# A change to a kernel

A Trainium2 kernel in raw Bass. Each change is traced through the code before it is run; then its result is given, and at the end why.

## The inputs

From the reference program:

~~~python
kernel_name = 'mk_xattn_ffn_d1_seqx_r4_a789c2'
~~~

The reference program's inputs, by name, type and shape:

~~~text
x: float32 [4, 512, 256]
ctx_1024: float32 [4, 512, 256]
L0_xattn_Wq: float32 [256, 256]
L0_xattn_bq: float32 [256]
L0_xattn_Wo: float32 [256, 256]
L0_xattn_bo: float32 [256]
L0_ffn_gate_w: float32 [8, 256]
L0_ffn_gate_b: float32 [8]
L0_ffn_w1: float32 [8, 256, 352]
L0_ffn_b1: float32 [8, 352]
L0_ffn_w3: float32 [8, 256, 352]
L0_ffn_b3: float32 [8, 352]
L0_ffn_w2: float32 [8, 352, 256]
L0_ffn_b2: float32 [8, 256]
L0_ffn_sw1: float32 [256, 352]
L0_ffn_sb1: float32 [352]
L0_ffn_sw3: float32 [256, 352]
L0_ffn_sb3: float32 [352]
L0_ffn_sw2: float32 [352, 256]
L0_ffn_sb2: float32 [256]
~~~

## The kernel

This version passes the check below. Parts that the changes do not touch are left out, as marked.

~~~python
from contextlib import ExitStack
import concourse.bass as bass
from concourse import mybir
ALU = mybir.AluOpType
ACT = mybir.ActivationFunctionType
AX_X = mybir.AxisListType.X
F32 = mybir.dt.float32
BF16 = mybir.dt.bfloat16
I32 = mybir.dt.int32
# ... lines 10 to 15 stand in the diff
    T = B * S
    NT = T // P
    TB = S // P
    DK = 16
    H = D // DK
    GH = 4
    NG = H // GH
    KC = D // P
    E, _, F = w1.shape
    FC = -(-F // P)
    FL = F - (FC - 1) * P
    MAX_BLOCKS = (T * TOP_K + E * (P - 1)) // P
    REG = T + P
    SPARE = E * REG
    SPARE_BLOCKS = MAX_BLOCKS - T * TOP_K // P
    assert S == 512 and D == 256 and H == 16 and FL % 32 == 0 and FL < P
    SCALE = float(DK) ** -0.5
    x_v = x.rearrange("b (j p) d -> b p j d", p=P)
    ctx_v = ctx_in.rearrange("b (j p) d -> b p j d", p=P)
    out_v = out.rearrange("b (j p) d -> (b j) p d", p=P)
    q_dram = nc.dram_tensor("q_parts", (B, 3 * NG, DK, GH * S), BF16).ap()
    k_dram = nc.dram_tensor("k_parts", (B, 3 * NG, DK, GH * S), BF16).ap()
    xs_dram = nc.dram_tensor("slot_rows", (SPARE + SPARE_BLOCKS * P, D), F32).ap()
    os_dram = nc.dram_tensor("block_results", (MAX_BLOCKS * P, D), F32).ap()
    with ExitStack() as stack:
        def sb(name, shape, dt=F32):
            return stack.enter_context(nc.sbuf_tensor(name, shape, dt))
        def sem(name):
            return stack.enter_context(nc.semaphore(name))
        xres = sb("xres", [P, NT, D])
        xn = sb("xn", [P, NT, D])
        wq_sb = sb("wq_sb", [P, KC, D])
        bq_sb = sb("bq_sb", [P, KC])
        bqs_sb = sb("bqs_sb", [P, KC])
# ... lines 50 to 62 stand in the diff
        rsum = sb("rsum", [P, S // 32])
        nmax = sb("nmax", [P, 2, GH * TB])
        mparts = sb("mparts", [P, 2, GH * TB], BF16)
        mT = sb("mT", [2 * GH * TB, P], BF16)
        sw13_sb = sb("sw13_sb", [P, KC, 2 * F])
        sw2_sb = sb("sw2_sb", [P, FC, D])
        sb13_sb = sb("sb13_sb", [P, FC, 2])
        gw_sb = sb("gw_sb", [P, KC, E])
        gb_sb = sb("gb_sb", [P, E])
        W13_N, W2_N, B13_N = E * KC * 2 * F, E * FC * D, E * 2 * F
        QK_N, V_N, PR_N, VG_N = NG * GH * S // 2, NT * D, 8 * S, 2 * TB * GH * 32
        arena = sb("arena", [P, max(W13_N + W2_N + B13_N, 2 * QK_N + V_N + PR_N + VG_N)])
# ... lines 75 to 80 stand in the diff
        o += PR_N
        v_grp = arena[:, o:o + VG_N].rearrange("p (r j h d) -> p r j h d", r=2, j=TB, h=GH)
        w13_sb = arena[:, 0:W13_N].rearrange("p (e k f) -> p e k f", e=E, k=KC)
        w2_sb = arena[:, W13_N:W13_N + W2_N].rearrange("p (e c d) -> p e c d", e=E, c=FC)
        b13_sb = arena[:, W13_N + W2_N:W13_N + W2_N + B13_N].rearrange("p (e f) -> p e f", e=E)
        PB = [("cst", 2 * TB * D), ("xT", KC * S), ("cT", KC * S), ("kf", KC * S), ("qf", KC * S),
              ("qparts", 3 * KC * S // 2), ("kparts", 3 * KC * S // 2)]
        FB = [("x2T", KC * T), ("sa", 2 * S), ("sz", 2 * S), ("shT", FC * S),
              ("xb", 2 * D), ("eo", 2 * D)]
        EB = [("xbT", 2 * D), ("ez", 2 * F), ("eh", 2 * F), ("ehT", 2 * FC * P)]
        assert sum(n for _, n in EB) <= KC * (T - S)
        work = sb("work", [P, max(sum(n for _, n in PB), sum(n for _, n in FB))])
        def carve(parts):
            at, got = 0, {}
            for name, n in parts:
                got[name] = work[:, at:at + n]
                at += n
            return got
        pb, fb, eb = carve(PB), carve(FB), carve(EB)
        cst = pb["cst"].rearrange("p (r j d) -> p r j d", r=2, j=TB)
        xT = pb["xT"].rearrange("p (k s) -> p k s", k=KC)
        cT = pb["cT"].rearrange("p (k s) -> p k s", k=KC)
        kf = pb["kf"].rearrange("p (k s) -> p k s", k=KC)
        qf = pb["qf"].rearrange("p (k s) -> p k s", k=KC)
        qparts = pb["qparts"].bitcast(BF16).rearrange("p (t k s) -> p t k s", t=3, k=KC)
        kparts = pb["kparts"].bitcast(BF16).rearrange("p (t k s) -> p t k s", t=3, k=KC)
# ... lines 107 to 153 left out
        ps = stack.enter_context(nc.psum_tensor("ps", [P, 8, 512], F32))
# ... lines 155 to 162 left out
        s_x = [sem(f"s_x{b}") for b in range(B)]
        s_c = [sem(f"s_c{r}") for r in range(2)]
        s_dve = sem("s_dve")
        s_act = sem("s_act")
        s_pool = sem("s_pool")
        s_ln = sem("s_ln")
        s_var = sem("s_var")
        s_y0 = sem("s_y0")
        s_xn = sem("s_xn")
        s_cTp = sem("s_cTp")
        s_xTp = sem("s_xTp")
        s_cT = sem("s_cT")
        s_xT = sem("s_xT")
        s_kp = sem("s_kp")
        s_qp = sem("s_qp")
        s_kf = sem("s_kf")
# ... lines 179 to 184 stand in the diff
        s_qd = sem("s_qd")
        s_st = [sem(f"s_st{g}") for g in range(NG)]
        s_mrow = [sem(f"s_mrow{g}") for g in range(NG)]
        s_ones = sem("s_ones")
        s_rp = sem("s_rp")
        s_rc = sem("s_rc")
        s_mp = sem("s_mp")
        s_mT = sem("s_mT")
        s_s2 = sem("s_s2")
        s_exp = sem("s_exp")
        s_pv = sem("s_pv")
        s_pvc = sem("s_pvc")
        s_vg = sem("s_vg")
        s_norm = sem("s_norm")
        s_gTp = sem("s_gTp")
        s_gT = sem("s_gT")
# ... lines 201 to 234 left out
        def loop(eng, lo, hi, body):
            with eng.Fori(lo, hi) as i:
                body(i)
# ... lines 238 to 241 left out
        SR = 7 * DK
# ... lines 243 to 257 left out
        def kinds(b, g):
            first, last = isinstance(b, int) and b == 0, isinstance(b, int) and b == B - 1
            return not first, not (last and g >= NG - 2), not (last and g == NG - 1)
        def batch_units(b):
            at, offs = 0, []
            for g in range(NG):
                offs.append(at)
                at += len(step_units(g, *kinds(b, g)))
            return offs, at
# ... lines 267 to 271 left out
        def _(sp):
# ... lines 273 to 275 left out
            def load(b, r, n):
                if n:
                    sp.wait_ge(s_cTp, 2 * (b - 1))
                sp.dma_start(cst[:, r, :, :], ctx_v[b]).then_inc(s_c[r], 16)
            sp.sem_inc(s_kd, 16)
# ... lines 281 to 283 left out
            for b in range(B):
                if b < 2:
                    load(b, b, 0)
                sp.dma_start(xres[:, TB * b:TB * b + TB, :], x_v[b]).then_inc(s_x[b], 16)
# ... lines 288 to 304 left out
            def parts_out(b, par, r):
                for ready, parts, dram, s in ((s_ks, kparts, k_dram, s_kd), (s_qs, qparts, q_dram, s_qd)):
# ... lines 307 to 309 left out
            def stacks(b, g):
                qd, kd = (dram[b].rearrange("(t g) d s -> g t d s", g=NG)[g] for dram in (q_dram, k_dram))
                for part in range(2):
                    rows = slice(3 * DK * part, 3 * DK * (part + 1))
                    sp.dma_start(q_st[rows, g, :, :].rearrange("p h s -> p (h s)"),
                                 qd[part:part + 1].to_broadcast([3, DK, GH * S])).then_inc(s_st[g], 16)
                    sp.dma_start(k_st[rows, g, :, :].rearrange("p h s -> p (h s)"), kd).then_inc(s_st[g], 16)
                rows = slice(6 * DK, 7 * DK)
                sp.dma_start(q_st[rows, g, :, :].rearrange("p h s -> p (h s)"), qd[2]).then_inc(s_st[g], 16)
                sp.dma_start(k_st[rows, g, :, :].rearrange("p h s -> p (h s)"), kd[0]).then_inc(s_st[g], 16)
            parts_out(0, 0, 0)
            load(2, 0, 1)
            sp.wait_ge(s_ones, 3)
            sp.wait_ge(s_kd, 32)
# ... lines 324 to 330 left out
            sp.wait_ge(s_kd, 16 * (B + 1))
# ... lines 332 to 338 left out
            def steps(b):
                _, _, _ = kinds(b, 0)
                last = isinstance(b, int) and b == B - 1
                for g in range(NG):
                    i = NG * b + g
                    if not (last and g == NG - 1):
                        mrow(b if g < NG - 1 else b + 1, (g + 1) % NG, i + 1)
                    if not last:
# ... lines 347 to 349 left out
            loop(sp, 1, B - 1, steps)
# ... lines 351 to 368 left out
            def rows_in(n, par, at):
                sp.wait_ge(s_xbp, n + 1)
                sp.dma_start(xb[:, par, :], xs_dram[bass.ds(at, P), :]).then_inc(s_xb[par], 16)
# ... lines 372 to 390 left out
            for j in range(NT):
                sp.wait_ge(s_fin, j + 1)
                sp.dma_start(out_v[j], xres[:, j, :]).then_inc(s_out, 16)
            sp.wait_ge(s_out, 16 * NT)
        @block.gpsimd
        def _(pool):
            chain = [0]
            def link(ins):
                chain[0] += 1
                ins.then_inc(s_pool, 1)
                pool.wait_ge(s_pool, chain[0])
# ... lines 402 to 404 left out
            link(pool.memset(ident[:, :], 0.0))
            link(pool.memset(ident_b[:, :], 0.0))
            link(pool.memset(tri[:, :], 1.0))
            for m in (ident, ident_b):
                pool.affine_select(out=m[:, :], in_=m[:, :], compare_op=ALU.not_equal, fill=1.0, base=0,
                                   pattern=[[-1, P]], channel_multiplier=1).then_inc(s_const, 1)
            pool.affine_select(out=tri[:, :], in_=tri[:, :], compare_op=ALU.is_gt, fill=0.0, base=0,
                               pattern=[[1, P]], channel_multiplier=-1).then_inc(s_const, 1)
            pool.memset(ones_b[:, :], 1.0).then_inc(s_const, 1)
            pool.iota(iota_e[:, :], [[1, E]], base=-E, channel_multiplier=0,
                      allow_small_or_imprecise_dtypes=True).then_inc(s_const, 1)
            pool.iota(iota_n[:, :], [[1, MAX_BLOCKS]], base=0, channel_multiplier=0,
                      allow_small_or_imprecise_dtypes=True).then_inc(s_const, 1)
            pool.iota(iota_c[:, :], [[P, NT]], base=0, channel_multiplier=0,
                      allow_small_or_imprecise_dtypes=True).then_inc(s_const, 1)
            pool.iota(iota_r[:, :], [[REG, E]], base=0, channel_multiplier=0,
                      allow_small_or_imprecise_dtypes=True).then_inc(s_const, 1)
            link(pool.memset(tB[:, :, :], 0.0))
# ... lines 423 to 438 stand in the diff
            def v_group(b, g):
                i = NG * b + g
                if i >= 2:
                    pool.wait_ge(s_pv, TB * (i - 1) + 2)
                pool.tensor_copy(v_grp[:, g % 2, :, :, 0:DK],
                                 v_all[:, TB * b:TB * b + TB, g, :, :].rearrange("p j d h -> p j h d")).then_inc(s_vg, 1)
            pool.wait_ge(s_v, 2 + 2 * B)
            for i in range(NG * B):
                v_group(i // NG, i % NG)
            for part, tiles in enumerate(((0, NT - TB), (NT - TB, NT))):
                pool.wait_ge(s_slots, part + 1)
                for j in range(*tiles):
                    for k in range(TOP_K):
                        pool.indirect_dma_start(
                            out=xs_dram, out_offset=bass.IndirectOffsetOnAxis(ap=slot[:, k, j:j + 1], axis=0),
                            in_=xn[:, j, :], in_offset=None).then_inc(s_scat, 16)
            pool.wait_ge(s_place, 1)
            pool.wait_ge(s_os[0], 16 * ((MAX_BLOCKS + 1) // 2) + 16)
            pool.wait_ge(s_os[1], 16 * (MAX_BLOCKS // 2) + 16)
            for j in range(NT):
                if j >= 4:
                    pool.wait_ge(s_fin, j - 3)
                for k in range(TOP_K):
                    pool.indirect_dma_start(
                        out=gath[:, j % 4, k, :], out_offset=None, in_=os_dram,
                        in_offset=bass.IndirectOffsetOnAxis(ap=place[:, k, j:j + 1], axis=0)).then_inc(s_g[j % 4], 16)
        @block.scalar
        def _(act):
            for s, n in ((s_cT, 2), (s_xT, 2), (s_kf, 2), (s_qf, 2), (s_exp, 2), (s_gT, 2),
                         (s_xbe, 1), (s_h, 2), (s_hT, 1)):
# ... lines 469 to 502 stand in the diff
                    for q in range(2):
                        act.wait_ge(s_s2, 2 * TB * i + 2 * t + q + 1)
                        r = 4 * (t % 2) + 2 * q
                        act.activation(probs[:, r:r + 2, :], ps[:, BS2 + 2 * q:BS2 + 2 * q + 2, :],
                                       ACT.Exp).then_inc(s_exp, 1)
            act.wait_ge(s_v, 2 + 2 * B)
            for i in range(NG):
                exps(i)
            def exps_and_guess(b):
# ... lines 512 to 518 stand in the diff
                    act.wait_ge(s_gTp, 2 * b + c + 1)
                    act.activation(x2T[:, b, c, :], ps[:, bank + c, :], ACT.Copy).then_inc(s_gT, 1)
            def exp_logits(part, lo, hi):
                act.wait_ge(s_lsh, part + 1)
                act.activation(lex[:, lo:hi, :], lsh[:, lo:hi, :], ACT.Exp).then_inc(s_lex, 1)
            def sh_first(b, c):
                rows = P if c < FC - 1 else FL
                act.wait_ge(s_up1, FC * b + c + 1)
                act.activation(sh_a[0:rows, c % 2, :], ps[0:rows, 2 * (c % 2), :], ACT.Identity,
                               bias=sb13_sb[0:rows, c, 0:1]).then_inc(s_a1, 1)
            def sh_silu(b, c):
                rows = P if c < FC - 1 else FL
                act.wait_ge(s_z1, FC * b + c + 1)
                if c == 0:
                    act.wait_ge(s_dn1, 4 * b + 4)
                act.activation(sh_hT[0:rows, c, :], sh_z[0:rows, c % 2, :], ACT.Silu).then_inc(s_h1, 1)
            def shared(b):
                sh_first(b, 0)
                sh_first(b, 1)
                sh_silu(b, 0)
                sh_first(b, 2)
                sh_silu(b, 1)
# ... lines 541 to 547 stand in the diff
            sh_first(0, 0)
            x2T_evac(B - 1, 4)
            sh_first(0, 1)
            sh_silu(0, 0)
            sh_first(0, 2)
            sh_silu(0, 1)
            sh_silu(0, 2)
            exp_logits(1, NT - TB, NT)
            for b in range(1, B - 1):
                shared(b)
            def x_evac(n, par):
                act.wait_ge(s_xbp, n + 3)
                act.wait_ge(s_up, n + 1)
                act.activation(xbT[:, par, :, :], ps[:, 0, 0:D].rearrange("p (k s) -> p k s", k=KC),
                               ACT.Copy).then_inc(s_xbe, 1)
            def h_make(n, par):
# ... lines 564 to 573 left out
            x_evac(1, 1)
            h_make(0, 0)
            def blocks(n, par, r):
                h_evac(n, par)
                x_evac(n + 2, par)
                h_make(n + 1, 1 - par)
            NP = (MAX_BLOCKS - 2) // 2 * 2
            pairs(act, NP, blocks)
            for n in range(NP, MAX_BLOCKS):
                h_evac(n, n % 2)
                if n + 2 < MAX_BLOCKS:
                    x_evac(n + 2, n % 2)
                if n + 1 < MAX_BLOCKS:
                    h_make(n + 1, 1 - n % 2)
            shared(B - 1)
        @block.vector
# ... lines 590 to 639 stand in the diff
                                    ps[:, 2 + half, :]).then_inc(s_v, 1)
                c0 = 3 * b
                dve.wait_ge(s_qf, 2 * b + 4)
                dve.wait_ge(s_qd, 16 * (b + 1))
# ... lines 644 to 649 stand in the diff
                dve.tensor_tensor(qparts[:, 2, :, :], qf[:, :, :], qparts[:, 1, :, :], ALU.subtract).then_inc(s_qs, 1)
            loop(dve, 0, B, project)
            at[0] += 3 * B
            STEP = GH * TB + 1 + 3
            A0 = at[0]
            def scores_tile(n, bank, u, par):
                dve.wait_ge(s_rp, n + 1)
                dve.tensor_reduce(nmax[:, par, u:u + 1], ps[:, BR + bank, :], AX_X, ALU.max, negate=True).then_inc(s_rc, 1)
            def max_parts(n, par, last_unit, c0):
                dve.wait_ge(s_rc, 3 + last_unit + 1)
                dve.wait_ge(s_rp, last_unit + 1)
                dve.tensor_copy(mparts[:, 0, :], nmax[:, par, :]).then_inc(s_dve, 1)
                dve.wait_ge(s_dve, c0 + 1)
                dve.tensor_tensor(mparts[:, 1, :], nmax[:, par, :], mparts[:, 0, :], ALU.subtract).then_inc(s_mp, 1)
            def max_rows(n, bank, after):
                dve.wait_ge(s_rp, n + 1)
# ... lines 666 to 671 left out
            def outputs_rsum(i, c0):
                dve.wait_ge(s_pvc, i + 2)
                dve.reciprocal(rsum[:, :], tA[:, :, DK]).then_inc(s_dve, 1)
            def outputs_scale(i, c0):
                dve.wait_ge(s_dve, c0 + 1)
                dve.tensor_tensor(tB[:, :, 0:DK], tA[:, :, 0:DK],
                                  rsum[:, :].rearrange("p (a b) -> p a b", b=1).to_broadcast([P, S // 32, DK]),
                                  ALU.mult).then_inc(s_dve, 1)
            def outputs_back(i, g, c0):
                dve.wait_ge(s_dve, c0 + 2)
                dve.transpose(aT[:, g, :], tB[:, :, :].rearrange("p a b -> p (a b)")).then_inc(s_norm, 1)
            def normalise(i, g, c0):
                outputs_copy(i)
                outputs_rsum(i, c0)
                outputs_scale(i, c0)
                outputs_back(i, g, c0)
            def x_one(n, bank, tile, k):
                dve.wait_ge(s_rp, n + 1)
                dve.tensor_tensor(xres[:, tile, :], ps[:, BR + bank, 0:D], xres[:, tile, :], ALU.add).then_inc(s_rc, 1)
# ... lines 691 to 703 left out
            def steps(b):
                offs, total = batch_units(b)
                rb = ring_base(b)
                for g in range(NG):
                    i = NG * b + g
                    with_wo, with_s1, with_m = kinds(b, g)
                    units = step_units(g, with_wo, with_s1, with_m)
                    c0 = A1 + 3 * i - 2 if with_m else A1 + 3 * i - 3
                    first_step = isinstance(i, int) and i == 0
                    if not first_step and not with_s1:
                        normalise(i - 1, (g - 1) % NG, c0)
                    for k, (kind, u) in enumerate(units):
                        n = rb + offs[g] + k
                        bank = bank_of(b, offs[g] + k)
                        if kind == "s1":
                            if u == 0:
                                dve.wait_ge(s_mp, i + 1)
# ... lines 721 to 727 stand in the diff
                            if u == 5 and not first_step:
                                outputs_rsum(i - 1, c0)
                            if u == 6 and not first_step:
                                outputs_scale(i - 1, c0)
                            if u == 7 and not first_step:
# ... lines 733 to 747 stand in the diff
                            dve.sem_inc(s_rc, 1)
# ... lines 749 to 756 stand in the diff
            steps(0)
            loop(dve, 1, B - 1, steps)
            steps(B - 1)
            normalise(NG * B - 1, NG - 1, A1 + 3 * (NG * B) - 4)
            for j in range(TB):
# ... lines 762 to 768 stand in the diff
                dve.tensor_copy(lg[:, TB * lo:TB * hi, :],
                                ps[:, bank, 0:TB * E * (hi - lo)].rearrange("p (j e) -> p j e", e=E)).then_inc(s_gl, 1)
            def sh_product(b, c):
                n = FC * b + c
                rows = P if c < FC - 1 else FL
                dve.wait_ge(s_a1, n + 1)
                if n >= 2:
                    dve.wait_ge(s_h1, n - 1)
                dve.scalar_tensor_tensor(sh_z[0:rows, c % 2, :], ps[0:rows, 2 * (c % 2) + 1, :],
                                         sb13_sb[0:rows, c, 1:2], sh_a[0:rows, c % 2, :],
                                         ALU.add, ALU.mult).then_inc(s_z1, 1)
            def sh_add(b, half):
                tile = TB * b + 2 * half
                dve.wait_ge(s_dn1, 4 * b + 2 * half + 6)
                dve.tensor_tensor(xres[:, tile:tile + 2, :],
                                  ps[:, 6 + half, :].rearrange("p (j d) -> p j d", j=2),
                                  xres[:, tile:tile + 2, :], ALU.add).then_inc(s_y1, 1)
            def link(ins):
                c[0] += 1
                ins.then_inc(s_dve, 1)
# ... lines 789 to 793 left out
            def choose(part, lo, hi):
                n, js = hi - lo, slice(lo, hi)
                link(dve.reduce_max(rt1[:, js], lg[:, js, :], axis=AX_X))
                dve.tensor_tensor(lsh[:, js, :], lg[:, js, :], over_e(rt1[:, js], n), ALU.subtract).then_inc(s_lsh, 1)
                dve.wait_ge(s_lex, part + 1)
                link(dve.reduce_sum(rt1[:, js], lex[:, js, :], axis=AX_X))
                link(dve.reciprocal(rt2[:, js], rt1[:, js]))
                link(dve.tensor_tensor(sco[:, js, :], lex[:, js, :], over_e(rt2[:, js], n), ALU.mult))
                link(dve.tensor_tensor(bia[:, js, :], sco[:, js, :], over_j(gb_sb[:, :], n), ALU.add))
                for k in range(TOP_K):
                    link(dve.reduce_max(rt1[:, js], bia[:, js, :], axis=AX_X))
                    link(dve.tensor_tensor(cand[:, js, :], bia[:, js, :], over_e(rt1[:, js], n), ALU.is_equal))
                    link(dve.tensor_tensor(cand[:, js, :], cand[:, js, :], over_j(iota_e[:, :], n), ALU.mult))
                    link(dve.tensor_reduce(rt2[:, js], cand[:, js, :], AX_X, ALU.min))
                    link(dve.tensor_tensor(oneh[:, k, js, :], over_j(iota_e[:, :], n), over_e(rt2[:, js], n), ALU.is_equal))
                    if k + 1 < TOP_K:
                        link(dve.scalar_tensor_tensor(bia[:, js, :], oneh[:, k, js, :], -3.0e38, bia[:, js, :],
                                                      ALU.mult, ALU.add))
                dve.tensor_tensor(selb[:, js, :], oneh[:, 0, js, :], oneh[:, 1, js, :], ALU.add).then_inc(s_sel, 1)
            def weights(lo, hi):
                js = slice(lo, hi)
                for k in range(TOP_K):
                    link(dve.tensor_tensor(cand[:, js, :], sco[:, js, :], oneh[:, k, js, :], ALU.mult))
                    link(dve.reduce_sum(rw[:, k, js], cand[:, js, :], axis=AX_X))
            def places():
                link(dve.scalar_tensor_tensor(shift[:, :], bend[:, 0:E], float(P), iota_r[:, :], ALU.mult, ALU.subtract))
                link(dve.tensor_tensor(cand[:, :, :], cnt[:, 0, :, :], cum[:, 0:NT, :], ALU.add))
                link(dve.tensor_tensor(cand[:, :, :], cand[:, :, :], over_j(shift[:, :], NT), ALU.add))
                for k in range(TOP_K):
                    link(dve.tensor_tensor(lsh[:, :, :], cand[:, :, :], oneh[:, k, :, :], ALU.mult))
                    link(dve.reduce_sum(slotf[:, k, :], lsh[:, :, :], axis=AX_X))
                dve.tensor_copy(place[:, :, :], slotf[:, :, :]).then_inc(s_place, 1)
            def take_counts(part, lo, hi):
                dve.wait_ge(s_cnt, part + 1)
                n = hi - lo
                dve.tensor_copy(cnt[:, :, lo:hi, :], ps[:, 7, 0:2 * n * E].rearrange(
                    "p (a j e) -> p a j e", a=2, j=n)).then_inc(s_cntc, 1)
                dve.wait_ge(s_cntc, part + 1)
            def slots(lo, hi):
                js = slice(lo, hi)
                for j in range(lo, hi):
                    link(dve.tensor_tensor(cum[:, j + 1, :], cnt[:, 1, j, :], cum[:, j, :], ALU.add))
                link(dve.tensor_tensor(cand[:, js, :], cnt[:, 0, js, :], cum[:, js, :], ALU.add))
                for k in range(TOP_K):
                    link(dve.tensor_tensor(lsh[:, js, :], cand[:, js, :], oneh[:, k, js, :], ALU.mult))
                    link(dve.reduce_sum(slotf[:, k, js], lsh[:, js, :], axis=AX_X))
                dve.tensor_copy(slot[:, :, js], slotf[:, :, js]).then_inc(s_slots, 1)
            def block_table():
                dve.tensor_copy(fill[:, :], cum[:, NT, :]).then_inc(s_fill, 1)
                link(dve.tensor_tensor(total[:, :], cum[:, NT, :], cum[:, 0, :], ALU.subtract))
# ... lines 844 to 847 left out
                link(dve.tensor_scalar(skip[:, :], nblk[:, :], -float(P), float(REG), ALU.mult, ALU.add))
                for e in range(E):
                    link(dve.tensor_tensor(bend[:, e + 1:e + 2], bend[:, e:e + 1], nblk[:, e:e + 1], ALU.add))
# ... lines 851 to 857 left out
                link(dve.tensor_tensor(cmpn[:, :, :], cmpn[:, :, :],
                                       skip[:, :].rearrange("p (a e) -> p a e", a=1).to_broadcast([P, MAX_BLOCKS, E]),
                                       ALU.mult))
                link(dve.reduce_sum(rowf[:, :], cmpn[:, :, :], axis=AX_X))
                link(dve.scalar_tensor_tensor(rowf[:, :], iota_n[:, :], float(P), rowf[:, :], ALU.mult, ALU.add))
# ... lines 863 to 900 left out
            def blocks(n, par):
# ... lines 902 to 905 left out
                dve.tensor_tensor(e_a[:, :], ps[:, 1 + 2 * par, 0:F], b13_sb[:, ex, 0:F], ALU.add).then_inc(s_dve, 1)
                dve.wait_ge(s_up, n + 3)
                dve.tensor_tensor(e_c[:, :], ps[:, 2 + 2 * par, 0:F], b13_sb[:, ex, F:2 * F], ALU.add).then_inc(s_upc, 1)
# ... lines 909 to 911 left out
                dve.tensor_tensor(e_z[:, par, :], e_a[:, :], e_c[:, :], ALU.mult).then_inc(s_z, 1)
# ... lines 913 to 927 left out
            def combine(j):
                dve.wait_ge(s_g[j % 4], 32 * (j // 4) + 32)
                dve.scalar_tensor_tensor(xres[:, j, :], gath[:, j % 4, 0, :], rw[:, 0, j:j + 1], xres[:, j, :],
                                         ALU.mult, ALU.add).then_inc(s_dve, 1)
                dve.wait_ge(s_dve, A4 + j + 1)
                dve.scalar_tensor_tensor(xres[:, j, :], gath[:, j % 4, 1, :], rw[:, 1, j:j + 1], xres[:, j, :],
                                         ALU.mult, ALU.add).then_inc(s_fin, 1)
            between = {0: [lambda: sh_product(B - 1, 0)], 1: [lambda: sh_product(B - 1, 1)],
                       2: [lambda: sh_product(B - 1, 2)], 6: [lambda: sh_add(B - 1, 0), lambda: sh_add(B - 1, 1)]}
            for j in range(NT):
                if j == NT - TB:
                    dve.wait_ge(s_y1, 1 + 2 * B)
                for step in between.get(j, []):
                    step()
                combine(j)
        @block.tensor
        def _(pe):
            for s, n in ((s_kp, 2), (s_qp, 2), (s_vp, 2), (s_pv, 2), (s_dn1, 4), (s_xbp, 2),
                         (s_up, 2), (s_hp, 2), (s_o, 2)):
                pe.sem_inc(s, n)
# ... lines 948 to 965 stand in the diff
                    for k in range(KC):
                        ins = pe.matmul(ps[:, 6 + c, :], wq_sb[:, k, P * c:P * c + P], cT[:, k, :],
                                        start=(k == 0), stop=(k == KC - 1))
                    ins.then_inc(s_kp, 1)
                pe.wait_ge(s_xT, 2 * b + 4)
                pe.wait_ge(s_qf, 2 * b + 2)
                for c in range(KC):
                    for k in range(KC):
                        ins = pe.matmul(ps[:, 4 + c, :], wq_sb[:, k, P * c:P * c + P], xT[:, k, :],
                                        start=(k == 0), stop=(k == KC - 1))
                    ins.then_inc(s_qp, 1)
                pe.wait_ge(s_kf, 2 * b + 4)
                for j in range(TB):
                    for c in range(KC):
                        ins = pe.transpose(ps[:, 2 + j // 2, D * (j % 2) + P * c:D * (j % 2) + P * c + P],
                                           kf[:, c, P * j:P * j + P], ident[:, :])
                    if j % 2:
                        ins.then_inc(s_vp, 1)
            def xn_tile(b, j, c):
                return xn[:, TB * b + j, P * c:P * c + P]
            for b in range(B):
                project(b, b % 2, b // 2)
            pe.wait_ge(s_v, 2 + 2 * B)
            pe.wait_ge(s_qf, 2 + 2 * B)
            pe.wait_ge(s_ones, 3)
            def scores_for_max(n, bank, slot_, u):
                j, c = u // TB, u % TB
                pe.wait_ge(s_rc, n + 1)
                pe.matmul(ps[:, BR + bank, :], q_st[0:SR, slot_, j, P * c:P * c + P], k_st[0:SR, slot_, j, :],
# ... lines 995 to 1000 left out
            def out_projection(n, bank, j):
                pe.wait_ge(s_rc, n + 1)
                for g in range(NG):
                    ins = pe.matmul(ps[:, BR + bank, 0:D], aT[:, g, P * j:P * j + P], wo_sb[:, g, :],
                                    start=(g == 0), stop=(g == NG - 1))
                ins.then_inc(s_rp, 1)
            def weighted_sum(i, g, t):
# ... lines 1008 to 1011 left out
                for j in range(GH):
                    ins = pe.matmul(ps[32 * j:32 * j + 32, BPV, :], v_grp[:, g % 2, t, j, :],
                                    probs[:, 4 * (t % 2) + j, :], start=(t == 0), stop=(t == TB - 1))
                ins.then_inc(s_pv, 1)
# ... lines 1016 to 1022 left out
            def steps(b):
                offs, total = batch_units(b)
                rb = ring_base(b)
                for g in range(NG):
# ... lines 1027 to 1033 left out
                    for t in range(TB):
                        for q in range(2):
                            pe.wait_ge(s_exp, 2 * TB * i + 2 * t + q + 1)
                            for j in (2 * q, 2 * q + 1):
                                ins = pe.matmul(ps[:, BS2 + j, :], k_st[0:SR + 2, g, j, P * t:P * t + P],
                                                q_st[0:SR + 2, g, j, :], start=True, stop=True)
                            ins.then_inc(s_s2, 1)
# ... lines 1041 to 1058 left out
            loop(pe, 1, B - 1, steps)
# ... lines 1060 to 1063 left out
            def router_transpose(b, bank):
                pe.wait_ge(s_xn, B + b + 1)
                pe.wait_ge(s_gT, 2 * b + 2)
                for c in range(KC):
                    for j in range(TB):
                        ins = pe.transpose(ps[:, bank + c, P * j:P * j + P], xn_tile(b, j, c), ident[:, :])
                    ins.then_inc(s_gTp, 1)
            def router_product(b, bank):
                pe.wait_ge(s_gT, 2 * b + 4)
                for j in range(TB):
                    at = E * (TB * b + j if b < B - 1 else j)
                    for k in range(KC):
                        ins = pe.matmul(ps[:, bank, at:at + E], x2T[:, b, k, P * j:P * j + P], gw_sb[:, k, :],
                                        start=(k == 0), stop=(k == KC - 1))
                ins.then_inc(s_gp, 1)
            def counts(part, lo, hi):
                pe.wait_ge(s_sel, part + 1)
                pe.wait_ge(s_y1, 2 * part + 1)
                sel = selb[:, lo:hi, :].rearrange("p j e -> p (j e)")
                n = (hi - lo) * E
                pe.matmul(ps[:, 7, 0:n], tri[:, :], sel, start=True, stop=True)
                pe.matmul(ps[:, 7, n:2 * n], ones_b[:, :], sel, start=True, stop=True).then_inc(s_cnt, 1)
            def sh_up(b, c):
# ... lines 1087 to 1090 left out
                for half in range(2):
                    for k in range(KC):
                        ins = pe.matmul(ps[0:rows, 2 * (c % 2) + half, :],
                                        sw13_sb[:, k, F * half + P * c:F * half + P * c + rows],
                                        x2T[:, b, k, :], start=(k == 0), stop=(k == KC - 1))
                ins.then_inc(s_up1, 1)
            def sh_down(b):
                pe.wait_ge(s_h1, FC * b + FC)
                pe.wait_ge(s_y1, 2 * b + 1)
                for j in range(TB):
                    for c in range(FC):
                        rows = P if c < FC - 1 else FL + 1
                        ins = pe.matmul(ps[:, 6 + j // 2, D * (j % 2):D * (j % 2) + D], sh_hT[0:rows, c, P * j:P * j + P],
                                        sw2_sb[0:rows, c, :], start=(c == 0), stop=(c == FC - 1))
                    ins.then_inc(s_dn1, 1)
# ... lines 1106 to 1139 left out
            def x_transpose(n, par, r):
                pe.wait_ge(s_xb[par], 16 * r + 16)
                pe.wait_ge(s_xbe, n + 1)
                for k in range(KC):
                    ins = pe.transpose(ps[:, 0, P * k:P * k + P], xb[:, par, P * k:P * k + P], ident[:, :])
                ins.then_inc(s_xbp, 1)
            def up(n, par, half, ex):
# ... lines 1147 to 1149 left out
                for k in range(KC):
                    ins = pe.matmul(ps[:, 1 + 2 * par + half, 0:F], xbT[:, par, k, :],
                                    w13_sb[:, ex, k, F * half:F * half + F], start=(k == 0), stop=(k == KC - 1))
                ins.then_inc((s_upa, s_up)[half], 1)
            def h_transpose(n, par):
                pe.wait_ge(s_h, n + 3)
                pe.wait_ge(s_hT, n + 1)
                for c in range(FC):
                    rows = P if c < FC - 1 else FL
                    ins = pe.transpose(ps[0:rows, 5, P * c:P * c + P], e_h[:, par, P * c:P * c + rows], ident[:, :])
                ins.then_inc(s_hp, 1)
            def down(n, par, ex):
                pe.wait_ge(s_hT, n + 2)
                pe.wait_ge(s_oe, n + 1)
                for c in range(FC):
                    rows = P if c < FC - 1 else FL + 1
                    ins = pe.matmul(ps[:, 6 + par, 0:D], e_hT[0:rows, par, c, :], w2_sb[0:rows, ex, c, :],
                                    start=(c == 0), stop=(c == FC - 1))
                ins.then_inc(s_o, 1)
# ... lines 1169 to 1217 left out
~~~

## The check

Each version is built for the chip and then run in the instruction-level simulator with its race detector on. The run must end, and the outputs must be finite and agree with the reference within bounds. A version can fail by a data race, a semaphore race, a deadlock, NaN or inf, wrong values, a read of memory that it has not written, or a refusal by the build. The simulator fills memory that was never written with NaN and refuses most reads of bytes that still belong to an earlier tile.

## Change 1, to the kernel above

~~~diff
--- before.py
+++ after.py
@@ -10,6 +10,7 @@
 P = 128
 EPS = 1e-5
 TOP_K = 2
+BF16_PAIR_OF_ONES = (1.0 + 127 / 2 ** 16)
 def xattn_moe_kernel(nc, x, ctx_in, wq, bq, wo, bo, gate_wt, gate_b, w1, b1, w3, b3, w2, b2,
                      sw1, sb1, sw3, sb3, sw2, sb2, out):
     B, S, D = x.shape
@@ -50,13 +51,13 @@
         wo_sb = sb("wo_sb", [P, NG, D])
         ident = sb("ident", [P, P])
         ident_b = sb("ident_b", [P, P], BF16)
-        stats = sb("stats", [P, TB, 6])
-        mv = sb("mv", [P, TB, 2])
-        var = sb("var", [P, TB])
-        lnv = sb("lnv", [P, TB])
-        y0 = sb("y0", [P, TB])
-        newt = sb("newt", [P, TB])
-        rstd = sb("rstd", [P, TB])
+        stats = sb("stats", [P, NT, 6])
+        mv = sb("mv", [P, NT, 2])
+        var = sb("var", [P, NT])
+        lnv = sb("lnv", [P, NT])
+        y0 = sb("y0", [P, NT])
+        newt = sb("newt", [P, NT])
+        rstd = sb("rstd", [P, NT])
         aT = sb("aT", [P, NG, S])
         tA = sb("tA", [P, S // 32, 32])
         tB = sb("tB", [P, S // 32, 32])
@@ -75,6 +76,7 @@
         q_st = arena[:, 0:QK_N].bitcast(BF16).rearrange("p (g h s) -> p g h s", g=NG, h=GH)
         k_st = arena[:, QK_N:2 * QK_N].bitcast(BF16).rearrange("p (g h s) -> p g h s", g=NG, h=GH)
         o = 2 * QK_N
+        k_ones = arena[96:128, QK_N:2 * QK_N]
         v_all = arena[:, o:o + V_N].rearrange("p (j g d h) -> p j g d h", j=NT, g=NG, h=GH)
         o += V_N
         probs = arena[:, o:o + PR_N].rearrange("p (r s) -> p r s", r=8)
@@ -179,6 +181,8 @@
         s_qf = sem("s_qf")
         s_vp = sem("s_vp")
         s_v = sem("s_v")
+        s_kc = sem("s_kc")
+        s_kr = sem("s_kr")
         s_ks = sem("s_ks")
         s_qs = sem("s_qs")
         s_kd = sem("s_kd")
@@ -423,16 +427,10 @@
             pool.memset(tB[:, :, DK:DK + 1], 1.0).then_inc(s_const, 1)
             pool.sem_inc(s_ks, 1)
             def split(b):
-                pool.wait_ge(s_kf, 2 * b + 4)
-                pool.wait_ge(s_kd, 16 * (b + 1))
-                pool.wait_ge(s_pool, 4 + 3 * b)
-                pool.tensor_copy(kparts[:, 0, :, :], kf[:, :, :]).then_inc(s_pool, 1)
-                pool.wait_ge(s_pool, 5 + 3 * b)
+                pool.wait_ge(s_kc, 2 * b + 1)
                 pool.wait_ge(s_vp, 2 * b + 4)
-                pool.tensor_tensor(kf[:, :, :], kf[:, :, :], kparts[:, 0, :, :], ALU.subtract).then_inc(s_pool, 1)
-                pool.wait_ge(s_pool, 6 + 3 * b)
-                pool.tensor_copy(kparts[:, 1, :, :], kf[:, :, :]).then_inc(s_pool, 1)
-                pool.wait_ge(s_pool, 7 + 3 * b)
+                pool.tensor_tensor(kf[:, :, :], kf[:, :, :], kparts[:, 0, :, :], ALU.subtract).then_inc(s_kr, 1)
+                pool.wait_ge(s_kc, 2 * b + 2)
                 pool.tensor_tensor(kparts[:, 2, :, :], kf[:, :, :], kparts[:, 1, :, :], ALU.subtract).then_inc(s_ks, 1)
             for b in range(B):
                 split(b)
@@ -469,34 +467,46 @@
                 act.sem_inc(s, n)
             act.wait_ge(s_bq, 16)
             act.activation(bqs_sb[:, :], bq_sb[:, :], ACT.Copy, scale=SCALE).then_inc(s_act, 1)
-            def rstd_guess(n):
+            def rstd_guess(n, lo=0, hi=TB):
                 act.wait_ge(s_var, n + 1)
-                act.activation(lnv[:, :], var[:, :], ACT.Ln).then_inc(s_act, 1)
+                act.activation(lnv[:, lo:hi], var[:, lo:hi], ACT.Ln).then_inc(s_act, 1)
                 act.wait_ge(s_act, n + 2)
-                act.activation(y0[:, :], lnv[:, :], ACT.Exp, scale=-0.5).then_inc(s_y0, 1)
-            for n in range(B):
-                rstd_guess(n)
-            def evac(b):
+                act.activation(y0[:, lo:hi], lnv[:, lo:hi], ACT.Exp, scale=-0.5).then_inc(s_y0, 1)
+            def ctx_evac(b):
                 act.wait_ge(s_kp, 2 * b + 2)
                 for c in range(KC):
                     act.wait_ge(s_cTp, 2 * b + c + 1)
                     act.activation(cT[:, c, :], ps[:, 2 + c, :], ACT.Copy).then_inc(s_cT, 1)
+            def tokens_evac(b):
                 act.wait_ge(s_qp, 2 * b + 2)
                 for c in range(KC):
                     act.wait_ge(s_xTp, 2 * b + c + 1)
                     act.activation(xT[:, c, :], ps[:, c, :], ACT.Copy).then_inc(s_xT, 1)
+            def k_evac(b):
                 act.wait_ge(s_vp, 2 * b + 2)
                 act.wait_ge(s_ks, b + 1)
                 for c in range(KC):
                     act.wait_ge(s_kp, 2 * b + c + 3)
                     act.activation(kf[:, c, :], ps[:, 6 + c, :], ACT.Identity, bias=bq_sb[:, c:c + 1]).then_inc(s_kf, 1)
+            def q_evac(b):
                 act.wait_ge(s_qs, b + 1)
                 for c in range(KC):
                     act.wait_ge(s_qp, 2 * b + c + 3)
                     act.activation(qf[:, c, :], ps[:, 4 + c, :], ACT.Identity, bias=bqs_sb[:, c:c + 1],
                                    scale=SCALE).then_inc(s_qf, 1)
+            def evac(b):
+                tokens_evac(b)
+                ctx_evac(b)
+                k_evac(b)
+                q_evac(b)
             act.wait_ge(s_act, 1)
-            loop(act, 0, B, evac)
+            rstd_guess(0)
+            ctx_evac(0)
+            rstd_guess(1, TB, NT)
+            tokens_evac(0)
+            k_evac(0)
+            q_evac(0)
+            loop(act, 1, B, evac)
             def exps(i):
                 for t in range(TB):
                     act.wait_ge(s_pv, TB * i + t + 1)
@@ -512,7 +522,7 @@
                 for g in range(NG):
                     exps(NG * b + g)
                     if g == 1:
-                        rstd_guess(B - 1 + b)
+                        rstd_guess(1 + b)
             loop(act, 1, B, exps_and_guess)
             def x2T_evac(b, bank):
                 for c in range(KC):
@@ -541,7 +551,7 @@
                 sh_silu(b, 2)
             x2T_evac(0, 3)
             x2T_evac(1, 3)
-            rstd_guess(2 * B - 1)
+            rstd_guess(1 + B)
             for b in range(2, B - 1):
                 x2T_evac(b, 3)
             exp_logits(0, 0, NT - TB)
@@ -590,50 +600,57 @@
         def _(dve):
             for s, n in ((s_v, 2), (s_qs, 1), (s_rc, 3), (s_pvc, 1), (s_y1, 1), (s_upc, 2), (s_oe, 2)):
                 dve.sem_inc(s, n)
-            dve.memset(k_st[96:128, :, :, :], 1.0).then_inc(s_ones, 1)
+            N_LN = 2 * TB + 4
+            LN_X1 = 2 * NT + 8
+            def norm_stats(at, tile, n=TB):
+                for j in range(n):
+                    dve.bn_stats(stats[:, at + j, :], xres[:, tile + j, :]).then_inc(s_ln, 1)
+            def norm_means(at=0, n=TB):
+                for j in range(at, at + n):
+                    dve.bn_aggr(mv[:, j, :], stats[:, j, :]).then_inc(s_ln, 1)
+            def norm_var(done, at=0, n=TB):
+                dve.wait_ge(s_ln, done)
+                dve.tensor_scalar_add(var[:, at:at + n], mv[:, at:at + n, 1], EPS).then_inc(s_var, 1)
+            def norm_rstd(done, guess, at=0, n=TB):
+                js = slice(at, at + n)
+                dve.wait_ge(s_y0, guess + 1)
+                dve.wait_ge(s_var, guess + 1)
+                dve.tensor_tensor(newt[:, js], y0[:, js], y0[:, js], ALU.mult).then_inc(s_ln, 1)
+                dve.wait_ge(s_ln, done + 1)
+                dve.tensor_tensor(newt[:, js], newt[:, js], var[:, js], ALU.mult).then_inc(s_ln, 1)
+                dve.wait_ge(s_ln, done + 2)
+                dve.tensor_scalar(newt[:, js], newt[:, js], -0.5, 1.5, ALU.mult, ALU.add).then_inc(s_ln, 1)
+                dve.wait_ge(s_ln, done + 3)
+                dve.tensor_tensor(rstd[:, js], newt[:, js], y0[:, js], ALU.mult).then_inc(s_ln, 1)
+            def norm_apply(done, at, tile):
+                dve.wait_ge(s_ln, done)
+                for j in range(TB):
+                    ins = dve.tensor_scalar(xn[:, tile + j, :], xres[:, tile + j, :], mv[:, at + j, 0:1],
+                                            rstd[:, at + j:at + j + 1], ALU.subtract, ALU.mult)
+                ins.then_inc(s_xn, 1)
+            dve.wait_ge(s_x[0], 16)
+            norm_stats(0, 0)
+            dve.wait_ge(s_ln, TB)
+            norm_means()
+            norm_var(2 * TB)
+            for b in range(1, B):
+                dve.wait_ge(s_x[b], 16)
+                norm_stats(TB * b, TB * b)
+            norm_rstd(NT + TB, 0)
+            norm_apply(NT + TB + 4, 0, 0)
+            norm_means(TB, NT - TB)
+            norm_var(2 * NT + 4, TB, NT - TB)
+            dve.memset(k_ones, BF16_PAIR_OF_ONES).then_inc(s_ones, 1)
             for r in range(2):
                 dve.memset(v_grp[:, r, :, :, DK:32], 1.0).then_inc(s_ones, 1)
-            N_LN = 2 * TB + 4
-            def norm_stats(n, b):
-                for j in range(TB):
-                    dve.bn_stats(stats[:, j, :], xres[:, TB * b + j, :]).then_inc(s_ln, 1)
-            def norm_means(n):
-                for j in range(TB):
-                    dve.bn_aggr(mv[:, j, :], stats[:, j, :]).then_inc(s_ln, 1)
-            def norm_var(n):
-                dve.wait_ge(s_ln, N_LN * n + 2 * TB)
-                dve.tensor_scalar_add(var[:, :], mv[:, :, 1], EPS).then_inc(s_var, 1)
-            def norm_rstd(n):
-                c0 = N_LN * n + 2 * TB
-                dve.wait_ge(s_y0, n + 1)
-                dve.wait_ge(s_var, n + 1)
-                dve.tensor_tensor(newt[:, :], y0[:, :], y0[:, :], ALU.mult).then_inc(s_ln, 1)
-                dve.wait_ge(s_ln, c0 + 1)
-                dve.tensor_tensor(newt[:, :], newt[:, :], var[:, :], ALU.mult).then_inc(s_ln, 1)
-                dve.wait_ge(s_ln, c0 + 2)
-                dve.tensor_scalar(newt[:, :], newt[:, :], -0.5, 1.5, ALU.mult, ALU.add).then_inc(s_ln, 1)
-                dve.wait_ge(s_ln, c0 + 3)
-                dve.tensor_tensor(rstd[:, :], newt[:, :], y0[:, :], ALU.mult).then_inc(s_ln, 1)
-            def norm_apply(n, b):
-                dve.wait_ge(s_ln, N_LN * (n + 1))
-                for j in range(TB):
-                    ins = dve.tensor_scalar(xn[:, TB * b + j, :], xres[:, TB * b + j, :], mv[:, j, 0:1],
-                                            rstd[:, j:j + 1], ALU.subtract, ALU.mult)
-                ins.then_inc(s_xn, 1)
-            def layer_norm(n, b):
-                norm_stats(n, b)
-                dve.wait_ge(s_ln, N_LN * n + TB)
-                norm_means(n)
-                norm_var(n)
-                norm_rstd(n)
-                norm_apply(n, b)
-            for b in range(B):
-                dve.wait_ge(s_x[b], 16)
-                if b:
-                    dve.wait_ge(s_xn, b)
-                layer_norm(b, b)
+            norm_rstd(2 * NT + 4, 1, TB, NT - TB)
+            for b in range(1, B):
+                norm_apply(LN_X1, TB * b, TB * b)
             at = [0]
             def project(b):
+                dve.wait_ge(s_kf, 2 * b + 4)
+                dve.wait_ge(s_kd, 16 * (b + 1))
+                dve.tensor_copy(kparts[:, 0, :, :], kf[:, :, :]).then_inc(s_kc, 1)
                 for half in range(2):
                     dve.wait_ge(s_vp, 2 * b + half + 3)
                     dve.tensor_copy(v_all[:, bass.ds(TB * b + 2 * half, 2), :, :, :].rearrange("p j g d h -> p (j g d h)"),
@@ -644,6 +661,8 @@
                 dve.tensor_copy(qparts[:, 0, :, :], qf[:, :, :]).then_inc(s_dve, 1)
                 dve.wait_ge(s_dve, c0 + 1)
                 dve.tensor_tensor(qf[:, :, :], qf[:, :, :], qparts[:, 0, :, :], ALU.subtract).then_inc(s_dve, 1)
+                dve.wait_ge(s_kr, b + 1)
+                dve.tensor_copy(kparts[:, 1, :, :], kf[:, :, :]).then_inc(s_kc, 1)
                 dve.wait_ge(s_dve, c0 + 2)
                 dve.tensor_copy(qparts[:, 1, :, :], qf[:, :, :]).then_inc(s_dve, 1)
                 dve.wait_ge(s_dve, c0 + 3)
@@ -721,7 +740,7 @@
                                 if g == 1 and with_wo:
                                     dve.wait_ge(s_rc, rb + offs[1] + 3)
                             if g == 1 and with_wo and u == 10:
-                                dve.wait_ge(s_ln, N_LN * (B - 1 + b) + TB)
+                                dve.wait_ge(s_ln, LN_X1 + N_LN * (b - 1) + TB)
                             scores_tile(n, bank, u, g % 2)
                             if u == 4 and not first_step:
                                 outputs_copy(i - 1)
@@ -733,15 +752,15 @@
                                 outputs_back(i - 1, (g - 1) % NG, c0)
                             if g == 1 and with_wo:
                                 if u == 0:
-                                    norm_stats(B - 1 + b, b - 1)
+                                    norm_stats(0, TB * (b - 1))
                                 if u == 10:
-                                    norm_means(B - 1 + b)
+                                    norm_means()
                                 if u == 11:
-                                    norm_var(B - 1 + b)
+                                    norm_var(LN_X1 + N_LN * (b - 1) + 2 * TB)
                             if g == 2 and u == 8 and with_wo:
-                                norm_rstd(B - 1 + b)
+                                norm_rstd(LN_X1 + N_LN * (b - 1) + 2 * TB, 1 + b)
                             if g == 2 and u == 9 and with_wo:
-                                norm_apply(B - 1 + b, b - 1)
+                                norm_apply(LN_X1 + N_LN * b, 0, TB * (b - 1))
                         elif kind == "m":
                             max_rows(n, bank, lambda: dve.wait_ge(s_mrow[g], 32 * (b + 1)))
                             dve.wait_ge(s_mT, i + 2)
@@ -749,8 +768,8 @@
                         else:
                             x_one(n, bank, TB * (b - 1) + u, k)
                     if g == 2 and with_wo and not with_s1:
-                        norm_rstd(B - 1 + b)
-                        norm_apply(B - 1 + b, b - 1)
+                        norm_rstd(LN_X1 + N_LN * (b - 1) + 2 * TB, 1 + b)
+                        norm_apply(LN_X1 + N_LN * b, 0, TB * (b - 1))
                     if with_s1:
                         s1_last = max(k for k, (kind, u) in enumerate(units) if kind == "s1")
                         max_parts(i + 2, g % 2, rb + offs[g] + s1_last, c0 + 2)
@@ -762,7 +781,13 @@
                 x_one(RING_END + j, (bank_of(1, 0) + (RING_END - ring_base(1)) + j) % 3, TB * (B - 1) + j, j)
             A2 = A1 + 3 * NG * B - 4 + 2
             dve.wait_ge(s_rc, 3 + RING_END + TB)
-            layer_norm(2 * B - 1, B - 1)
+            last = LN_X1 + N_LN * (B - 1)
+            norm_stats(0, NT - TB)
+            dve.wait_ge(s_ln, last + TB)
+            norm_means()
+            norm_var(last + 2 * TB)
+            norm_rstd(last + 2 * TB, 1 + B)
+            norm_apply(last + N_LN, 0, NT - TB)
             c = [A2]
             def logits(lo, hi, bank):
                 dve.wait_ge(s_gp, hi)
@@ -948,18 +973,26 @@
             pe.wait_ge(s_const, 12)
             pe.wait_ge(s_wq, 16)
             def project(b, par, r):
-                pe.wait_ge(s_c[par], 16 * r + 16)
-                pe.wait_ge(s_v, 2 * b + 2)
-                for c in range(KC):
-                    for j in range(TB):
-                        ins = pe.transpose(ps[:, 2 + c, P * j:P * j + P], cst[:, par, j, P * c:P * c + P], ident[:, :])
-                    ins.then_inc(s_cTp, 1)
-                pe.wait_ge(s_xn, b + 1)
-                pe.wait_ge(s_xT, 2 * b + 2)
-                for c in range(KC):
-                    for j in range(TB):
-                        ins = pe.transpose(ps[:, c, P * j:P * j + P], xn_tile(b, j, c), ident[:, :])
-                    ins.then_inc(s_xTp, 1)
+                def ctx_transpose():
+                    pe.wait_ge(s_c[par], 16 * r + 16)
+                    pe.wait_ge(s_v, 2 * b + 2)
+                    for c in range(KC):
+                        for j in range(TB):
+                            ins = pe.transpose(ps[:, 2 + c, P * j:P * j + P], cst[:, par, j, P * c:P * c + P], ident[:, :])
+                        ins.then_inc(s_cTp, 1)
+                def tokens_transpose():
+                    pe.wait_ge(s_xn, b + 1)
+                    pe.wait_ge(s_xT, 2 * b + 2)
+                    for c in range(KC):
+                        for j in range(TB):
+                            ins = pe.transpose(ps[:, c, P * j:P * j + P], xn_tile(b, j, c), ident[:, :])
+                        ins.then_inc(s_xTp, 1)
+                if b == 0:
+                    ctx_transpose()
+                    tokens_transpose()
+                else:
+                    tokens_transpose()
+                    ctx_transpose()
                 pe.wait_ge(s_cT, 2 * b + 4)
                 pe.wait_ge(s_kf, 2 * b + 2)
                 for c in range(KC):
~~~

### Trace

1. The hunks, in order.
- `BF16_PAIR_OF_ONES` is a new constant.
- `stats`, `mv`, `var`, `lnv`, `y0`, `newt`, `rstd` widen from TB to NT.
- `k_ones` is an fp32 view of arena partitions 96:128, columns QK_N to 2*QK_N.
- Semaphores `s_kc` and `s_kr` are new.
- Pool `split` loses two copies and its `s_pool` waits.
- ACT `rstd_guess` takes a slice. `evac` is cut into four parts and batch 0 is peeled. Guess indices become 1+b and 1+B.
- DVE layer norm is regrouped as batch 0, then batches 1..B-1, with new `s_ln` constants. `project` gains the two k copies.
- In the steps and the tail, the `s_ln` constants change.
- PE `project` swaps the two transposes for b > 0.

2. Does the constant hold two bf16 ones? fp32 1.0 is 0x3F800000. 127/2^16 is 127*128/2^23, so the mantissa is 16256 = 0x3F80 and the word is 0x3F803F80. Both halves are 0x3F80, a bf16 one, and the number is exact in fp32. The old memset covered all of `k_st` on partitions 96:128, which is 2*QK_N bf16 = QK_N fp32. The new view covers the same bytes. The output dtype is F32 and it starts at partition 96, a legal start.

3. The memset now comes late. Who needs it? SP does `sp.wait_ge(s_ones, 3)` before the stacks write rows 96:112, and PE does `pe.wait_ge(s_ones, 3)` before reading rows up to SR+2 = 114. The increments are still one from `k_ones` and two from `v_grp`, three in all. Pool fills `v_grp` only at columns 0:DK, which are other bytes.

4. `s_ln` by hand, with TB = 4.
- `norm_stats(0, 0)` reaches 4, and the wait is TB. `norm_means()` reaches 8, and `norm_var(2 * TB)` waits 8.
- Stats of the other batches add NT-4, giving NT+4. `norm_rstd(NT + TB, 0)` waits NT+5, NT+6 and NT+7, then leaves NT+8. `norm_apply(NT + TB + 4, ...)` waits NT+8.
- `norm_means(TB, NT - TB)` reads stats whose increments that wait covers, and reaches 2NT+4. `norm_var(2 * NT + 4, ...)` matches.
- `norm_rstd(2 * NT + 4, 1, ...)` ends at 2NT+8 = LN_X1, which every later `norm_apply` waits for.

5. Steps and tail. At b = 1 the stats give LN_X1+4 and the wait is `LN_X1 + N_LN * (b - 1) + TB`, the same number. Means give +8, rstd +12, and `norm_apply(LN_X1 + N_LN * b, ...)` waits +12. The phases b = 1..B-1 end at LN_X1+12(B-1), which is `last`. The tail waits last+4, last+8 and last+12. All agree.

6. The guesses. `s_act` is 1 after `bqs_sb`. Guess 0 brings it to 2 and waits 2, and guess 1 brings it to 3 and waits 3. The loop runs n = 2..B and the tail n = B+1. `s_var` gets 2 from the start, B-1 from the steps and 1 from the tail, B+2 in all; the last guess waits n+1 = B+2. `norm_rstd(..., 1 + b)` waits `s_y0` at b+2, which guess n = b+1 supplies. Other users of `s_act` in unprinted lines cannot be checked.

7. Could the removed `dve.wait_ge(s_xn, b)` leave a write-after-read open? In the start phase batch 0 uses columns 0:4 and the others 4:NT, so no column is written twice. The first rewrite of `mv[:, 0:4]` and `rstd[:, 0:4]` is in steps(1). Before it DVE waited `s_qf` in `project`, which ACT raised after PE's q product, and PE had waited `s_xn` before the tokens' transposes. That chain orders the reads before the write. `y0[:, 0:4]` at n = 2 follows `s_var` = 3, raised after DVE waited past its earlier reads of `y0`. `lnv` follows the same wait.

8. Does ACT's peeled order hang against DVE and PE? Guess 0 needs `s_var` = 1, which DVE gives without ACT. `ctx_evac(0)` needs `s_kp` >= 2 (preset) and `s_cTp`. PE's b = 0 branch transposes the context first, needing `s_c[0]` and `s_v` >= 2, which DVE presets before any wait. Guess 1 needs `s_var` = 2; DVE gets there after `norm_rstd(..., 0)`, which needs only guess 0. `tokens_evac(0)` then meets PE's `s_xn` >= 1. No cycle.

9. PE order at b = 1. `tokens_transpose` waits `s_xn` >= 2 and `s_xT` >= 4; the latter means ACT emptied banks 0 and 1 of batch 0. `ctx_transpose` waits `s_v` >= 4, so DVE has read banks 2 and 3. ACT's `evac` has tokens, context, k, q, the same order. At b = B-1 the waits are `s_xT` >= 2B and `s_v` >= 2B, supplied by B-1 batches plus presets of 2. `xT` is rewritten only after `s_qp` 2b+2, and `cT` after `s_kp` 2b+2. The v transposes go into banks 2 and 3 after `s_cT` 2b+4. No bank has two engines on it unordered.

10. The k chain at b = 0. ACT raises `s_kf` to 4. DVE waits 4 and `s_kd` >= 16, copies part 0 and raises `s_kc` to 1. Pool waits 1 and `s_vp` >= 4, so PE is done reading `kf`; it subtracts in place and raises `s_kr` to 1. DVE waits `s_kr` >= 1, writes part 1, and `s_kc` is 2. Pool waits 2, writes part 2 and raises `s_ks` to 2. At batch b the waits are 2b+1, b+1 and 2b+2, matching two, one and two increments per trip.

11. Is Pool's second read of its own `kf` ordered? The Trainium skill's GPSIMD page says consecutive Pool instructions are no barrier between cores. Here Pool waits `s_kc` 2b+2, which DVE raises only after `s_kr`, the completion of the subtraction.

12. Buffers freed? `k_evac(b+1)` overwrites `kf` after `s_ks` b+2, which follows both DVE copies through `s_kc` and Pool's own reads. `kparts` part 0 waits `s_kd` 16(b+1), so the earlier DMA is done; part 2 on Pool inherits that through `s_kc`. The removed `s_pool` waits have no other printed user after them.

13. Does DVE waiting `s_kd` at the head of `project` close a loop? For b >= 1 it needs SP's k store of batch b-1, which needs `s_ks` of batch b-1, independent of DVE's batch b. For batch 0 SP's store precedes its `s_ones` wait, which DVE met earlier. Lines 324 to 330 are not printed; nothing printed makes them depend on batch b.

14. Does DVE waiting `s_kr` mid-`project` close one? Pool needs `s_vp` 2b+4, which the DVE copies of v already waited for, and `s_kc` 2b+1, raised first. The `s_dve` counts stay three per trip, since the k copies use `s_kc`.

15. Space grows by 13 words per added tile column, 13*(NT-4)*4 bytes per partition, small; the total cannot be formed from the printed lines.

16. Weighing: every new count matches, the new copies are legal DVE casts, and no unordered pair appeared. The riskiest new access is DVE's copy of `kf` into `kparts[:, 1]` between two Pool instructions, closed by `dve.wait_ge(s_kr, b + 1)` and `pool.wait_ge(s_kc, 2 * b + 2)`. The forecast is that the version passes.

Verdict before the run: it passes the check (chance of passing: 88 in 100).

### Result

The version passed the check.

## Why change 1 passed

A near version produced NaN or inf:

~~~text
NonfiniteError: dt.float32@ps_set+1536:[[4096, 128], [1, 1024]]_acted has 65536 nonfinite elements, 50%
~~~

From that version to this one:

~~~diff
--- before.py
+++ after.py
@@ -11,5 +11,5 @@
 EPS = 1e-5
 TOP_K = 2
-BF16_PAIR_OF_ONES = (1.0 + 127 / 2 ** 14)
+BF16_PAIR_OF_ONES = (1.0 + 127 / 2 ** 16)
 def xattn_moe_kernel(nc, x, ctx_in, wq, bq, wo, bo, gate_wt, gate_b, w1, b1, w3, b3, w2, b2,
                      sw1, sb1, sw3, sb3, sw2, sb2, out):
~~~

The easiest break is the fill of `k_ones`. The old memset wrote 1.0 through the BF16 view `k_st[96:128, :, :, :]`. The new one writes the same bytes through an fp32 view, so each word must hold two bf16 ones. That layout, given by the code and the number formats, decides the case. `(1.0 + 127 / 2 ** 16)` has mantissa 127 × 128 = 16256 = 0x3F80, so the word is 0x3F803F80.

The near version's `127 / 2 ** 14` gives mantissa 127 × 512 = 65024 = 0xFE00 and word 0x3F80FE00. The high half is still 1; the low half, read as bf16, is -2^125. SP overwrites rows 96:112, but the matmul reads `k_st[0:SR + 2, ...]` with SR = 112, so rows 112 and 113 keep the fill. There they multiply two rows of `q_st`, likely the negated maxima from `mparts`.

Every second key's score then becomes enormous. Keys are the output's partitions, so half the partitions go bad: 65536 of 128 × 1024 elements, the 50% reported. The 1024 columns fit the two banks that each `ACT.Exp` reads, and `_acted` points likely to that instruction. The message does not name the constant, but the two versions differ in nothing else.

On a chip. No chip run of this version is shown, and a pass in the simulator leaves that open.

The trace in hindsight. The forecast was right. Step 2 decided it: it worked out 0x3F803F80, found a bf16 one in both halves and matched the byte range; the near run failed on that constant alone. Step 3 rightly placed the rows read up to 114 and the three increments of `s_ones`. Step 16 ranked the `kf` copy as the riskiest access; the near run instead exercised the fill. Step 13 leaned on lines 324 to 330, and step 6 on unprinted users of `s_act`; the pass settles both for the simulator only. The trace named no second fault.

To carry over. When a memset of packed bf16 ones is rewritten through an fp32 view, work out the fp32 bit pattern and read both 16-bit halves; then find which of the filled rows survive until a matmul reads them.
